# A change to a kernel

A Trainium2 kernel in raw Bass. Each change is traced through the code before it is run; then its result is given, and at the end why.

## The inputs

From the reference program:

~~~python
kernel_name = 'mk_hybrid_d2_jaxref_r8_187ce4'
~~~

The reference program's inputs, by name, type and shape:

~~~text
L0_attn_a_X: float32 [4, 512, 128]
L0_attn_a_Wq: float32 [128, 1024]
L0_attn_a_Wk: float32 [128, 256]
L0_attn_a_Wv: float32 [128, 256]
L0_attn_a_Wpost: float32 [1024, 128]
L0_attn_b_Wq: float32 [128, 256]
L0_attn_b_Wk: float32 [128, 256]
L0_attn_b_Wv: float32 [128, 128]
L0_attn_b_Wo: float32 [128, 128]
L0_attn_b_lambda_q1: float32 [8]
L0_attn_b_lambda_k1: float32 [8]
L0_attn_b_lambda_q2: float32 [8]
L0_attn_b_lambda_k2: float32 [8]
L0_attn_b_gamma: float32 [128]
L0_attn_b_beta: float32 [128]
L0_ffn_W_r: float32 [128, 128]
L0_ffn_W_k: float32 [128, 128]
L0_ffn_W_v: float32 [128, 128]
L0_ffn_mu_r: float32 [128]
L0_ffn_mu_k: float32 [128]
L1_attn_a_cpe1_w: float32 [128, 1, 3]
L1_attn_a_cpe1_b: float32 [128]
L1_attn_a_norm1_g: float32 [128]
L1_attn_a_norm1_b: float32 [128]
L1_attn_a_in_w: float32 [128, 128]
L1_attn_a_in_b: float32 [128]
L1_attn_a_actp_w: float32 [128, 128]
L1_attn_a_actp_b: float32 [128]
L1_attn_a_dwc_w: float32 [128, 1, 3]
L1_attn_a_dwc_b: float32 [128]
L1_attn_a_qk_w: float32 [128, 256]
L1_attn_a_qk_b: float32 [256]
L1_attn_a_lepe_w: float32 [128, 1, 3]
L1_attn_a_lepe_b: float32 [128]
L1_attn_a_out_w: float32 [128, 128]
L1_attn_a_out_b: float32 [128]
L1_attn_a_cpe2_w: float32 [128, 1, 3]
L1_attn_a_cpe2_b: float32 [128]
L1_attn_a_norm2_g: float32 [128]
L1_attn_a_norm2_b: float32 [128]
L1_attn_a_fc1_w: float32 [128, 512]
L1_attn_a_fc1_b: float32 [512]
L1_attn_a_fc2_w: float32 [512, 128]
L1_attn_a_fc2_b: float32 [128]
L1_attn_b_wq_w: float32 [128, 128]
L1_attn_b_wq_b: float32 [128]
L1_attn_b_wk_w: float32 [128, 128]
L1_attn_b_wk_b: float32 [128]
L1_attn_b_wv_w: float32 [128, 128]
L1_attn_b_wv_b: float32 [128]
L1_attn_b_wo_w: float32 [128, 128]
L1_attn_b_wo_b: float32 [128]
L1_ffn_w_router: float32 [128, 8]
L1_ffn_w_gating: float32 [128, 8]
L1_ffn_w_gate: float32 [8, 128, 512]
L1_ffn_w_up: float32 [8, 128, 512]
L1_ffn_w_down: float32 [8, 512, 128]
~~~

## The kernel

This version passes the check below. Parts that the changes do not touch are left out, as marked.

~~~python
from contextlib import ExitStack
import numpy as np
import concourse.bass as bass
from concourse import mybir
P = 128
C = 128
B = 4
T = 512
N = B * T
NT = N // P
TPC = T // P
HH = 4
# ... lines 13 to 29 left out
W_COLS = [
# ... lines 31 to 33 left out
    ("f_wr", 128), ("f_wk", 128), ("f_wv", 128),
# ... lines 35 to 38 left out
V_COLS = [
    "f_mur", "f_muk", "c_qb", "c_kb", "c_ob", "b_gamma", "b_beta",
    "cpe1_w0", "cpe1_w1", "cpe1_w2", "cpe1_b", "n1_g", "n1_b", "in_b", "actp_b",
    "dwc_w0", "dwc_w1", "dwc_w2", "dwc_b", "q_b", "k_b", "lepe_w0", "lepe_w1", "lepe_w2", "lepe_b",
    "out_b", "cpe2_w0", "cpe2_w1", "cpe2_w2", "cpe2_b", "n2_g", "n2_b",
# ... lines 44 to 52 left out
def build(nc, wide_w, x_in, wts, cst, vec, moe_w, stack_n, out):
    wofs, wn = offsets(W_COLS)
    kofs, kn = offsets(K_COLS)
    with ExitStack() as ctx:
# ... lines 57 to 59 left out
        def sem(name):
            if name not in sems:
                sems[name] = ctx.enter_context(nc.semaphore(name))
            return sems[name]
# ... lines 64 to 73 left out
        xn = sb("xn", [P, N])
# ... lines 75 to 77 left out
        pbuf = sb("pbuf", [P, 8, T])
# ... lines 79 to 97 left out
        ps = ctx.enter_context(nc.psum_tensor("ps", [P, 8, T], F32))
        def w(name, a=0, n=None):
            o, full = wofs[name]
            return wsb[:, o + a:o + a + (full - a if n is None else n)]
# ... lines 102 to 130 left out
        pflat = pbuf[:, :, :].rearrange("p s t -> p (s t)")
# ... lines 132 to 136 left out
        p_all = [pbuf[:, i, :] for i in range(P_SLOTS)]
# ... lines 138 to 155 left out
        def link(dve, ins):
            dchain[0] += 1
            ins.then_inc(sem("dve_chain"), 1)
            dve.wait_ge(sem("dve_chain"), dchain[0])
        def stage_end(eng, s):
            eng.drain().then_inc(sem("stage_done"), 1)
# ... lines 162 to 168 stand in the diff
                   (2, 0): arena[:, 10752:11264], (1, 3): arena[:, 11264:11776], (2, 1): sq[:, 0:T],
                   (2, 2): arena[:, 11776:12288], (2, 3): sq[:, 2 * T:3 * T], (9, 3): sq[:, 2 * T:3 * T],
                   (3, 0): arena[:, 0:T], (3, 1): arena[:, T:2 * T], (3, 2): arena[:, 2 * T:3 * T],
                   (4, 0): arena[:, 0:T], (4, 1): arena[:, T:2 * T], (4, 2): arena[:, 2 * T:3 * T]}
        def ln_at(i, c):
            return ln_order.index((i, c)) + 1
# ... lines 175 to 178 left out
            return ln_room[i, c] if (i, c) in ln_room else ch(sq, c)
        def ln_center(pe, i, c, src):
            nc.tensor.matmul(ln_banks(i, c)[0], k("center"), ch(src, c), start=True, stop=True) \
                .then_inc(sem("ln_cent"), 1)
        def ln_var(pe, i, c):
# ... lines 184 to 196 stand in the diff
        def ln_log(act, i, c, kept=False):
            act.wait_ge(sem("ln_var"), ln_at(i, c))
            nc.scalar.activation(ln_factor(i, c), ln_factor(i, c) if kept else ln_banks(i, c)[1], ACT.Ln, bias=v("eps")) \
                .then_inc(sem("ln_log"), 1)
        def ln_root(act, i, c):
            act.wait_ge(sem("ln_log"), ln_at(i, c))
            nc.scalar.activation(ln_factor(i, c), ln_factor(i, c), ACT.Exp, scale=-0.5).then_inc(sem("ln_rec"), 1)
# ... lines 204 to 215 stand in the diff
            if g:
                link(dve, last)
                last = nc.vector.tensor_scalar(ch(dst, c), ch(dst, c), v(g), v(b), ALU.mult, ALU.add)
            last.then_inc(sem("ln_out"), 1)
        def ln_dve(dve, i, dst, g=None, b=None):
            for c in range(B):
                ln_scale(dve, i, c, dst, g, b)
        def x_at(stage, c):
            return B * ("mix0", "norm", "mix1", "linear", "experts").index(stage) + c + 1
        def conv_dve(dve, dst, src, c, center, left, right, bias):
            d, s = ch(dst, c), ch(src, c)
            link(dve, nc.vector.tensor_scalar(d, s, v(center), v(bias), ALU.mult, ALU.add))
            link(dve, nc.vector.scalar_tensor_tensor(d[:, 1:T], s[:, 0:T - 1], v(left), d[:, 1:T], ALU.mult, ALU.add))
            return nc.vector.scalar_tensor_tensor(d[:, 0:T - 1], s[:, 1:T], v(right), d[:, 0:T - 1],
                                                  ALU.mult, ALU.add)
# ... lines 231 to 240 left out
            sp.wait_ge(sem("x_loaded"), 16)
            sp.wait_ge(sem("const_loaded"), 32)
        def load_pe(pe):
            pe.wait_ge(sem("x_loaded"), 16)
            pe.wait_ge(sem("const_loaded"), 32)
# ... lines 246 to 252 stand in the diff
        NGA = 16
        AT_K, AT_Q, AT_V, AT_PROJECT = 0, (2, 6), 12, 15
        NORM_AT, RECIP_U, NEGATE_U = (11, 13), 6, UNITS - 1 - LEAD_A
        def unit(u):
            p, i, j = u // PAIRS, u % PAIRS // 2, u % 2
# ... lines 258 to 280 left out
        def a_pe(pe):
# ... lines 282 to 292 left out
            def project_k(g):
                bank, done = take("k", g, 0)
                at = (g % HH) * DA
                nc.tensor.matmul(bank, wide_k[:, at:at + P], ch(xn, g // HH), start=True, stop=True).then_inc(done, 1)
            def project_q(g, p):
                bank, done = take("q", g, p)
                nc.tensor.matmul(bank, wide_q[g % HH][:, p * P:(p + 1) * P], ch(xn, g // HH), start=True, stop=True).then_inc(done, 1)
            def project_v(b, half):
                bank, done = take("v", b, half)
                for j in range(2):
                    t = b * TPC + 2 * half + j
                    last = nc.tensor.matmul(bank[:, j * HH * DA:(j + 1) * HH * DA], xn[:, t * P:(t + 1) * P],
# ... lines 305 to 327 left out
            def values(k):
                g, p, first = k // 4, k % 4 // 2, k % 2 * 2
# ... lines 330 to 332 left out
                if first == 0 and k >= 2:
                    pe.wait_ge(sem("a_oset"), k // 2)
                    pe.wait_ge(sem("a_sums"), k // 2)
                for i in (first, first + 1):
                    at = 4 * k + 2 * (i - first)
# ... lines 338 to 351 left out
            ln_pe(pe, 0, x)
            pe.wait_ge(sem("wide_loaded"), 80)
            pe.wait_ge(sem("weights_loaded"), 16)
            pe.wait_ge(sem("ln_out"), B)
# ... lines 356 to 390 left out
                    if u == AT_V and v_half(g):
                        project_v(*v_half(g))
                    if u == AT_PROJECT and g >= 1:
                        project_out(g - 1)
            values(4 * NGA - 1)
# ... lines 396 to 420 stand in the diff
            def job(*which):
                bank, n, _ = spare[which]
                act.wait_ge(sem(f"a_job{bank}"), n + 1)
                return spare_bank[bank]
            def high_k(g):
# ... lines 426 to 453 left out
            ln_act(act, 0)
# ... lines 455 to 464 left out
            for g in range(NGA):
                for u in range(UNITS):
# ... lines 467 to 483 left out
                    if u == 3 and g >= 1:
                        copy_out(g - 1, 1)
                    if u == 11:
                        copy_sums(g, 0)
                    if u == 12:
# ... lines 489 to 503 stand in the diff
                nc.vector.memset(st_b[m][DA:DA + 2, :, :], 0.0)
            for m in range(4):
                nc.vector.memset(kc[m][DA:DA + 2, 0, :], 0.0)
                last = nc.vector.memset(kc[m][DA:DA + 2, 1, :], 1.0)
            last.then_inc(sem("a_zero"), 1)
        def a_dve(dve):
# ... lines 510 to 557 left out
            def norm(g, pair):
# ... lines 559 to 565 left out
            ln_dve(dve, 0, xn)
# ... lines 567 to 581 left out
            for g in range(NGA):
                for u in range(UNITS):
# ... lines 584 to 603 left out
                    if g >= 1:
                        if u == RECIP_U:
                            recip(g - 1)
                        if u in NORM_AT:
                            norm(g - 1, NORM_AT.index(u))
            add(NGA - 2)
            mix_rates(dve)
# ... lines 611 to 623 stand in the diff
            ln_scale(dve, 1, 3, xn)
            att_b.proj_dve(dve, att_b.jobs()[:att_b.first])
            mix_shift(dve, 0, 1, 3)
        def a_pool(pool):
            nc.gpsimd.memset(ones_a, 1.0)
            for c in range(B):
                pool.wait_ge(sem("ln_out"), c + 1)
                nc.gpsimd.tensor_tensor(ch(x, c), ch(x, c), ch(xn, c), ALU.add).then_inc(sem("x_plus_n"), 1)
            def split_v(g):
# ... lines 633 to 636 left out
                src = v_wide[:, b % 2, g % HH, :, :]
                nc.gpsimd.tensor_copy(va[m][:, 0], src).then_inc(sem("a_vcopy"), 1)
                pool.wait_ge(sem("a_vcopy"), g + 1)
                nc.gpsimd.tensor_tensor(va[m][:, 1], src, va[m][:, 0], ALU.subtract).then_inc(sem("a_vset"), 1)
# ... lines 641 to 696 left out
        class Narrow:
            def __init__(self, n, ln, tensors, groups_per_batch, heads, bias, masked, before):
                self.n, self.ln, self.tensors, self.gpb = n, ln, tensors, groups_per_batch
# ... lines 700 to 704 left out
                self.first = 2 * tensors + 1
# ... lines 706 to 714 left out
            def at(self, name, count):
# ... lines 716 to 722 left out
                whole = {"ones": 1, "rows": 256, "vproj": B, "vset": B, "add": B, "proj": e.np, "hi": e.np,
# ... lines 724 to 726 left out
                         "rec": e.ng // 2, "norm": e.ng // 2, "pr": e.ng // 2}
# ... lines 728 to 737 left out
            def weights(self, g, i):
                r = (TPC * g + i) % 3
                return pbuf[:, HH * r:HH * (r + 1), :] if r < 2 else p_more
# ... lines 741 to 743 left out
            def jobs(self):
# ... lines 745 to 748 left out
                first = self.first
                if self.masked:
                    return [(kind, k, 4 if j == 0 else 6 + (j - 1) % 2, which[j - 2] if j >= first else None)
                            for j, (kind, k) in enumerate(which)]
                return [(kind, k, (0, 3, 1, 4, 2)[j] if j < first else 6 + (j - first) % 2, which[j - 2] if j >= first + 2 else None)
                        for j, (kind, k) in enumerate(which)]
            def proj_pe(self, pe, jobs):
                for kind, k, bank, before in jobs:
                    b = k if kind == "values" else self.tile(k)[0]
                    if self.masked:
                        pe.wait_ge(sem("ln_out"), ln_at(self.ln, 2 if b == 0 or bank == 6 and b < 3 else 3))
                    elif bank <= 4:
                        pe.wait_ge(sem("ln_out"), ln_at(self.ln, bank % 3))
                    else:
                        pe.wait_ge(sem("ln_out"), ln_at(*((self.ln, 3) if b == 3 else (1, 3))))
# ... lines 764 to 766 left out
                    if kind == "tile":
                        _, side, tj = self.tile(k)
                        nc.tensor.matmul(ps[:, bank, :], w(f"{self.n}_w{side}", tj * P, P), ch(xn, b), start=True,
                                         stop=True).then_inc(self.s("proj"), 1)
                    else:
                        for i in range(TPC):
                            t = TPC * b + i
                            last = nc.tensor.matmul(ps[:, bank, i * C:(i + 1) * C], xn[:, t * P:(t + 1) * P],
# ... lines 775 to 803 left out
            def mask_dve(self, dve, first, last):
                dve.wait_ge(sem("ln_out"), ln_at(self.ln, last - 1))
                nc.vector.tensor_scalar(maskrow[0:1, first * T:last * T], xn[0:1, first * T:last * T], 0.0, -3e38,
                                        ALU.is_equal, ALU.mult).then_inc(self.s("mask"), 1)
            def proj_dve(self, dve, jobs):
                for kind, k, bank, _ in jobs:
# ... lines 810 to 817 left out
                    else:
                        dve.wait_ge(self.s("vproj"), self.at("vproj", k + 1))
                        dst = v_narrow[:, TPC * k:TPC * (k + 1), :]
                        src = ps[:, bank, :].rearrange("p (i n) -> p i n", i=TPC)
                        if self.masked:
                            nc.vector.tensor_tensor(dst, src, w("c_vb").unsqueeze(1).broadcast_to([P, TPC, C]),
                                                    ALU.add).then_inc(self.s("vset"), 1)
                        else:
                            nc.vector.tensor_copy(dst, src).then_inc(self.s("vset"), 1)
# ... lines 827 to 835 left out
            def store(self, sp, idx):
# ... lines 837 to 841 left out
                for (at, part), ready in zip(blocks, ("hi", "mid", "lo")):
                    sp.wait_ge(self.s(ready), self.at(ready, idx + 1))
                    src = n_parts[self.home(idx)][:, part, :]
                    count = len(range(*at.indices(6)))
                    sp.dma_start(dst[at].rearrange("a r t -> r a t"),
                                 src.unsqueeze(1).broadcast_to([P, count, T])).then_inc(self.put(idx), 16)
# ... lines 848 to 877 left out
            def drop_mask(self, sp, first, last):
                sp.wait_ge(self.s("mask"), self.at("mask", 1 if first == 0 else 2))
                for p in range(2):
                    sp.dma_start(n_mask[first:last, p].unsqueeze(0),
                                 maskrow[0:1, first * T:last * T].rearrange("o (b t) -> o b t", t=T)) \
                        .then_inc(self.s("maskput"), 16)
                sp.wait_ge(self.s("maskput"), self.at("maskput", 32 if first == 0 else 64))
            def sp(self, sp):
# ... lines 886 to 906 left out
                def give(q):
# ... lines 908 to 911 left out
                    if q >= 1:
                        sp.wait_ge(self.s("norm"), self.at("norm", q))
# ... lines 914 to 929 left out
            def pe(self, pe, meanwhile=None):
                def take(kind, n):
# ... lines 932 to 935 left out
                    elif f == 2 * PAIRS:
                        pe.wait_ge(sem("ln_out"), ln_at(self.ln, 3))
# ... lines 938 to 980 left out
                def project(q, half):
# ... lines 982 to 984 left out
                    pe.wait_ge(self.s("norm"), self.at("norm", q + 1))
# ... lines 986 to 995 left out
                if self.masked:
                    ln_center(pe, self.ln, 3, x)
                    self.proj_pe(pe, jobs[self.first:early])
                for n in range(2 * PAIRS):
                    pass1(n)
                    if self.masked:
                        if n == 1:
                            ln_var(pe, self.ln, 3)
                        if n >= PAIRS:
                            self.proj_pe(pe, [jobs[early + n - PAIRS]])
                    else:
                        if n == 0:
                            mix_rk(pe, 0, 3)
                        if n == 2:
                            mix_v(pe, 0, 3)
                        if n == 5:
                            pe.wait_ge(sem("x_done"), x_at("mix0", 3))
                            ln_center(pe, self.ln, 3, x)
                        if n == 7:
                            ln_var(pe, self.ln, 3)
                        if n >= 1:
                            self.proj_pe(pe, [jobs[self.first + n - 1]])
# ... lines 1018 to 1031 left out
                if meanwhile:
                    meanwhile(pe)
                for half in range(2):
                    project(self.ng // 2 - 1, half)
            def act(self, act):
                def copy_out(q):
                    act.wait_ge(self.s("av"), self.at("av", TPC * (2 * q + 2)))
                    if q >= 2:
                        act.wait_ge(self.s("norm"), self.at("norm", q - 1))
# ... lines 1041 to 1053 stand in the diff
                    ln_roots(act, (self.ln, 3))
                    self.proj_act(act, jobs[11:])
                for g in range(self.ng):
                    for t in range(PAIRS):
                        n, i, p = PAIRS * g + t, t // 2, t % 2
                        act.wait_ge(self.s("t"), self.at("t", n + 1))
# ... lines 1060 to 1069 left out
            def dve(self, dve, meanwhile=None):
# ... lines 1071 to 1095 left out
                if self.masked:
                    self.proj_dve(dve, jobs[self.first:early])
                else:
                    self.scale_dve(dve)
                for n in range(2 * PAIRS):
# ... lines 1101 to 1103 left out
                    if self.masked:
                        if n == 5:
                            ln_scale(dve, self.ln, 3, xn)
# ... lines 1107 to 1109 left out
                    else:
                        if n >= 1:
                            self.proj_dve(dve, [jobs[self.first + n - 1]])
                        if n == 3:
                            mix_add(dve, 0, 3)
                        if n == 9:
                            ln_scale(dve, self.ln, 3, xn)
# ... lines 1117 to 1122 left out
                            turn(g + 1)
                        if t == 6 and g >= 2 and g % 2 == 0:
                            recip(g // 2 - 1)
                        if t == 7 and g >= 3 and (g - 1) % self.gpb == 0:
                            add((g - 1) // self.gpb - 1)
                recip(self.ng // 2 - 1)
# ... lines 1129 to 1134 stand in the diff
                                        n_parts[self.home(idx)][:, 1, :], ALU.subtract).then_inc(self.s("lo"), 1)
            def pool(self, pool):
                def norm(q):
                    pool.wait_ge(self.s("recgot"), self.at("recgot", 16 * (q + 1)))
                    if q >= 1:
                        pool.wait_ge(self.s("pr"), self.at("pr", q))
                    nc.gpsimd.tensor_tensor(onorm[:, 0, :], osum_n[:, q % 2, :], n_inv, ALU.mult) \
                        .then_inc(self.s("norm"), 1)
                def operands(g):
# ... lines 1144 to 1147 left out
                    src = v_narrow[:, TPC * b:TPC * (b + 1), :]
                    at = 16 * (g % 2)
                    if self.masked:
                        last = nc.gpsimd.tensor_copy(
                            vn[g % 4][:, :, :, at:at + D8], src[:, :, gb * HH * D8:(gb + 1) * HH * D8]
                            .rearrange("p i (h d) -> p i h d", h=HH))
                    else:
                        for j in range(2):
                            last = nc.gpsimd.tensor_copy(
                                vn[g % 4][:, :, j:HH:2, at:at + D8], src[:, :, gb * 2 * D8:(gb + 1) * 2 * D8]
# ... lines 1158 to 1175 left out
                for kind, k, _, _ in jobs[self.first if self.masked else 0:len(jobs) - PAIRS]:
# ... lines 1177 to 1185 left out
                for g in range(self.ng):
                    if g >= 3 and g % 2 == 1:
                        norm((g - 3) // 2)
# ... lines 1189 to 1191 left out
                norm(self.ng // 2 - 1)
        att_b = Narrow("b", 2, 2, 8, 2, {"q": "zero", "k": "zero"}, False, None)
        att_c = Narrow("c", 9, 1, 4, 4, {"q": "c_qb", "k": "c_kb"}, True, att_b)
        def early_norm_pe(pe):
            pe.wait_ge(att_b.s("exp"), att_b.units)
            pe.wait_ge(att_b.s("oset"), att_b.ng // 2)
# ... lines 1198 to 1208 stand in the diff
            nc.vector.tensor_tensor(ch(x, c), ch(x, c), ch(pb[0], c), ALU.add).then_inc(sem("x_done"), 1)
        def mix_banks(r, c):
            if r == 0:
# ... lines 1212 to 1264 stand in the diff
        def mix_shift(dve, r, i, c):
            dve.wait_ge(sem("ln_out"), ln_at(i, c))
            for j, (mu, name) in enumerate((("f_mur", "mix_r_in"), ("f_muk", "mix_k_in"))):
                d, s = pbuf[:, 4 * j + c, :], ch(xn, c)
                link(dve, nc.vector.tensor_scalar(d, s, v(mu), None, ALU.mult))
                nc.vector.scalar_tensor_tensor(d[:, 1:T], s[:, 0:T - 1], small[:, 24 + j:25 + j], d[:, 1:T],
                                               ALU.mult, ALU.add).then_inc(sem(name), 1)
        def mix_add(dve, r, c):
            dve.wait_ge(sem("mix_v"), B * r + c + 1)
# ... lines 1274 to 1290 stand in the diff
        TOK = pb[1]
        KT = parts_out[:, :, :, :].rearrange("p a b t -> p (a b t)").bitcast(F32)[:, 0:N]
        mats = osum[:, 0, :]
        kvs = osum[:, 1, :]
        rkv = onorm[:, 0, :]
        def sub(t, c):
            return t[:, c * P:(c + 1) * P]
# ... lines 1298 to 1305 stand in the diff
                nc.tensor.matmul(bankB[c], w("m_actp"), ch(XN, c), start=True, stop=True).then_inc(sem("l_in"), 1)
            for c in range(B):
                pe.wait_ge(sem("l_silu"), c + 1)
                nc.tensor.matmul(bankA[c], w("m_qk", P, P), ch(XI, c), start=True, stop=True).then_inc(sem("l_qk"), 1)
            for c in range(B):
# ... lines 1311 to 1346 left out
            for c in range(B):
                pe.wait_ge(sem("l_dn"), c + 1)
                nc.tensor.matmul(bankA[c], k("ident"), ch(X1, c), start=True, stop=False)
            for c in range(B):
                pe.wait_ge(sem("l_rkvset"), c + 1)
                nc.tensor.matmul(bankB[c], sub(rkv, c), ch(QF, c), start=True, stop=True).then_inc(sem("l_num"), 1)
            for c in range(B):
                pe.wait_ge(sem("l_lg"), c + 1)
# ... lines 1355 to 1361 stand in the diff
                    pe.wait_ge(sem("ln_out"), ln_at(7, c))
                else:
                    pe.wait_ge(sem("l_gelu"), n - 1)
                nc.tensor.matmul(bankA[c], w("m_fc1", f * P, P), ch(XN, c), start=True, stop=True) \
                    .then_inc(sem("l_fc1"), 1)
            def fc2(n):
                c, f = hidden(n)
                pe.wait_ge(sem("l_gelu"), n + 1)
                nc.tensor.matmul(bankB[c], w("m_fc2", f * P, P), pbuf[:, 4 * (f % 2) + c, :], start=(f == 0),
                                 stop=(f == FB - 1)).then_inc(sem("l_fc2"), 1)
            for n in range(B * FB):
# ... lines 1373 to 1375 left out
                if n == 12:
                    for c in range(2):
                        pe.wait_ge(sem("x_done"), x_at("linear", c))
                        ln_center(pe, 8, c, x)
            fc2(B * FB - 2)
            fc2(B * FB - 1)
            for c in range(2):
                ln_var(pe, 8, c)
            for c in range(2, B):
                pe.wait_ge(sem("x_done"), x_at("linear", c))
                ln_center(pe, 8, c, x)
# ... lines 1387 to 1394 stand in the diff
            for c in range(B):
                act.wait_ge(sem("l_conv"), c + 1)
                nc.scalar.activation(ch(XI, c), ch(XI, c), ACT.Silu).then_inc(sem("l_silu"), 1)
# ... lines 1398 to 1403 stand in the diff
            for c in range(B):
                act.wait_ge(sem("l_qk"), B + c + 1)
                act.wait_ge(sem("l_signs"), 1)
                nc.scalar.activation(ch(EQ, c), bankB[c], ACT.Relu, bias=less_q, scale=-1.0).then_inc(sem("l_relu"), 1)
                act.wait_ge(sem("l_relu"), c + 1)
# ... lines 1409 to 1415 left out
                act.wait_ge(sem("l_den"), c + 1)
                nc.scalar.activation(ch(XIL, c), bankA[c], ACT.Ln, bias=v("tiny")).then_inc(sem("l_dn"), 1)
            for c in range(B):
                act.wait_ge(sem("l_dn"), c + 1)
                nc.scalar.activation(ch(XIL, c), ch(XIL, c), ACT.Exp, scale=-1.0).then_inc(sem("l_inv"), 1)
# ... lines 1421 to 1427 stand in the diff
                if f >= 2:
                    act.wait_ge(sem("l_fc2"), n - 3)
                nc.scalar.activation(pbuf[:, 4 * (f % 2) + c, :], bankA[c], ACT.Gelu, bias=v(f"fc1_b{f}")) \
                    .then_inc(sem("l_gelu"), 1)
# ... lines 1432 to 1453 stand in the diff
            for c in range(B):
                dve.wait_ge(sem("l_qk"), c + 1)
                nc.vector.tensor_scalar(ch(EK, c), bankA[c], v("k_b"), 0.0, ALU.add, ALU.min).then_inc(sem("l_neg"), 1)
            for c in range(B):
                dve.wait_ge(sem("l_exp"), c + 1)
# ... lines 1459 to 1466 left out
            conv_dve(dve, XN, XI, 2, "lepe_w1", "lepe_w0", "lepe_w2", "lepe_b").then_inc(sem("l_lepe"), 1)
# ... lines 1468 to 1471 left out
            conv_dve(dve, XN, XI, 3, "lepe_w1", "lepe_w0", "lepe_w2", "lepe_b").then_inc(sem("l_lepe"), 1)
# ... lines 1473 to 1477 left out
                nc.vector.tensor_tensor(ch(XIL, c), ch(XIL, c), ch(GATE, c), ALU.mult).then_inc(sem("l_ig"), 1)
            for c in range(B):
                dve.wait_ge(sem("l_ig"), c + 1)
                dve.wait_ge(sem("l_num"), c + 1)
                nc.vector.tensor_tensor(ch(EQ, c), bankB[c], ch(XIL, c), ALU.mult).then_inc(sem("l_gated"), 1)
# ... lines 1483 to 1490 stand in the diff
                nc.vector.tensor_tensor(ch(x, c), ch(x, c), ch(X1, c), ALU.add).then_inc(sem("x_done"), 1)
            ln_dve(dve, 8, xn)
        def lin_pool(pool):
            for c in range(2):
                pool.wait_ge(sem("l_silu"), c + 1)
                pool.wait_ge(sem("l_in"), 2 * c + 2)
                d, s, t = ch(XN, c), ch(XI, c), ch(xn, c)
# ... lines 1498 to 1505 left out
            for c in range(B):
# ... lines 1507 to 1511 left out
                nc.gpsimd.tensor_tensor(ch(XN, c), ch(XN, c), ch(GATE, c), ALU.mult).then_inc(sem("l_lg"), 1)
# ... lines 1513 to 1520 left out
        gate_sb = [pbuf[:, j, :] for j in range(4)]
        hid = [pbuf[:, 4 + j, :] for j in range(4)]
# ... lines 1523 to 1530 left out
        def moe_pe(pe, r, i):
            if r == 1:
                ln_pe(pe, i, x)
            else:
                pe.wait_ge(sem("moe_split"), TPC * NGA)
            for t in range(NT):
                pe.wait_ge(sem("ln_out"), ln_at(i, t // TPC))
                last = nc.tensor.matmul(ps[:, 0, t * 2 * NE:(t + 1) * 2 * NE], xn[:, t * P:(t + 1) * P], w("e_route"),
# ... lines 1539 to 1543 left out
            def begin_attention(n):
                if n == 1:
                    pe.wait_ge(sem("x_done"), x_at("experts", 2))
                    ln_center(pe, 9, 0, x)
                if n == 2:
                    ln_center(pe, 9, 1, x)
                if n == 4:
                    ln_var(pe, 9, 0)
                if n == 5:
                    pe.wait_ge(sem("ln_kept"), 1)
                    ln_center(pe, 9, 2, x)
                if n == 7:
                    pe.wait_ge(sem("ln_kept"), 2)
                    ln_var(pe, 9, 1)
                if n == 9:
                    pe.wait_ge(sem("ln_kept"), 3)
                    ln_var(pe, 9, 2)
                if n in (15, 16, 17):
                    att_c.proj_pe(pe, att_c.jobs()[n - 15:n - 14])
            def chunk(c, fresh, begin=False):
# ... lines 1564 to 1573 left out
                for n in range(NU):
# ... lines 1575 to 1577 left out
                    product(g_bank[n % 2], 0, e, f, parts(xn[:, :])[:, at, 1], xn_rest[:, at], True, True) \
# ... lines 1579 to 1594 left out
                chunk(B - 1, False, True)
        def moe_act(act, r, i):
            if r == 1:
                ln_act(act, i)
            for s2, scale in ((0, 1.0), (1, 10.0)):
# ... lines 1600 to 1605 stand in the diff
                if n == 2:
                    ln_square(act, 9, 0)
                    keep(ch(xn, 0), ln_banks(9, 0)[0])
                if n == 3:
                    ln_square(act, 9, 1)
                if n == 5:
                    act.wait_ge(sem("ln_var"), ln_at(9, 0))
                    keep(ln_factor(9, 0), ln_banks(9, 0)[1])
                if n == 6:
                    ln_square(act, 9, 2)
                if n == 8:
# ... lines 1617 to 1622 stand in the diff
                    for c in range(3):
                        ln_root(act, 9, c)
                if n == 17:
                    for idx in range(2):
                        att_c.high(act, idx, att_c.jobs()[idx][2])
# ... lines 1628 to 1643 left out
        def moe_dve(dve, r, i):
            if r == 1:
                ln_dve(dve, i, xn)
# ... lines 1647 to 1662 left out
            def scaled(c, e):
                cc = c + B * r
                dve.wait_ge(sem(f"e_wgot{e % 2}"), (NE // 2) * 16 * cc + 16 * (e // 2) + 16)
                nc.vector.tensor_tensor(xs[e % 2], xn[:, bass.ds(c * T, T)], w_rows[e % 2], ALU.mult) \
# ... lines 1667 to 1670 left out
            def begin_attention(n):
                if n in (12, 13, 14):
                    ln_scale(dve, 9, n - 12, xn, held=n == 12)
# ... lines 1674 to 1679 left out
            def chunk(c, last, begin=False):
# ... lines 1681 to 1697 left out
                nc.vector.tensor_tensor(x[:, at], x[:, at], y_bank, ALU.add).then_inc(sem("x_done"), 1)
# ... lines 1699 to 1729 left out
        def moe_pool(pool, r, i):
            for c in range(B):
                pool.wait_ge(sem("ln_out"), ln_at(i, c))
                nc.gpsimd.tensor_tensor(ch(xn_rest, c), ch(xn, c), parts(ch(xn, c))[:, :, 1], ALU.subtract) \
# ... lines 1734 to 1801 left out
        def _(dve):
# ... lines 1803 to 1807 left out
            lin_dve(dve)
# ... lines 1809 to 1849 left out
def kernel(**inputs):
# ... lines 1851 to 1867 left out
    pack = {
# ... lines 1869 to 1874 left out
        "f_wr": a[Fp + "W_r"].T, "f_wk": a[Fp + "W_k"].T, "f_wv": a[Fp + "W_v"].T,
# ... lines 1876 to 1882 left out
    vecs = {
        "f_mur": a[Fp + "mu_r"], "f_muk": a[Fp + "mu_k"], "c_qb": narrow_vec(a[Cp + "wq_b"]),
        "c_kb": narrow_vec(a[Cp + "wk_b"]), "c_ob": a[Cp + "wo_b"], "b_gamma": a[Bp + "gamma"],
        "b_beta": a[Bp + "beta"], "n1_g": a[M + "norm1_g"], "n1_b": a[M + "norm1_b"], "in_b": a[M + "in_b"],
        "actp_b": a[M + "actp_b"], "q_b": a[M + "qk_b"][:C], "k_b": a[M + "qk_b"][C:], "out_b": a[M + "out_b"],
        "n2_g": a[M + "norm2_g"], "n2_b": a[M + "norm2_b"], "fc2_b": a[M + "fc2_b"],
# ... lines 1889 to 1912 left out
~~~

## The check

Each version is built for the chip and then run in the instruction-level simulator with its race detector on. The run must end, and the outputs must be finite and agree with the reference within bounds. A version can fail by a data race, a semaphore race, a deadlock, NaN or inf, wrong values, a read of memory that it has not written, or a refusal by the build. The simulator fills memory that was never written with NaN and refuses most reads of bytes that still belong to an earlier tile. The race detector takes semaphore waits and drains, with what follows from them, as order. Queue order serves between TensorE's matmuls and transposes, except in the row-tile case below; on another engine it does not order a compute instruction's write after an earlier compute instruction's read, whatever the distance. It also counts as data races, when nothing orders them, two engines on one PSUM bank and 32-partition quadrant, reads included; two matmuls from different row tiles of one tiling mode into one bank and quadrant; and two Pool instructions in which different Q7 cores both read or both write the same 16 partitions, the cores being counted from each operand's start partition. A wait on an engine's compute instruction covers its earlier compute instructions. Most reads of SBUF or PSUM bytes last written under another tensor's name are refused, padding included.

## Change 1, to the kernel above

~~~diff
--- before.py
+++ after.py
@@ -162,7 +162,8 @@
             eng.wait_ge(sem("stage_done"), 5 * s)
         ln_order = [(0, c) for c in range(B)] + [(1, 0), (1, 1), (1, 2), (2, 0), (2, 1), (2, 2), (1, 3), (2, 3)] + \
             [(3, 0), (3, 1), (3, 2), (4, 0), (4, 1), (4, 2), (3, 3), (4, 3)] + \
-            [(i, c) for i in range(5, 11) for c in range(B)]
+            [(5, 0), (5, 1), (5, 2), (6, 0), (5, 3), (6, 1), (6, 2), (6, 3)] + \
+            [(i, c) for i in range(7, 11) for c in range(B)]
         ln_bank = {(1, 0): (0, 3), (1, 1): (1, 4), (1, 2): (2, 5), (2, 0): (0, 3), (2, 1): (1, 4), (2, 2): (2, 5),
                    (1, 3): (6, 7), (2, 3): (5, 4), (9, 0): (6, 4), (9, 1): (7, 4), (9, 2): (6, 4), (9, 3): (5, 4)}
         ln_room = {(1, 0): arena[:, 10752:11264], (1, 1): arena[:, 11264:11776], (1, 2): arena[:, 11776:12288],
@@ -184,13 +185,12 @@
             pe.wait_ge(sem("ln_sq"), ln_at(i, c))
             nc.tensor.matmul(ln_banks(i, c)[1], k("mean"), ln_factor(i, c), start=True, stop=True) \
                 .then_inc(sem("ln_var"), 1)
-        def ln_pe(pe, i, src, src_ready=None, first=0):
-            for c in range(B):
-                if src_ready:
-                    pe.wait_ge(sem(src_ready), first + c + 1)
+        def ln_pe(pe, i, src):
+            for c in range(B):
                 ln_center(pe, i, c, src)
-            for c in range(B):
-                ln_var(pe, i, c)
+                if c >= 1:
+                    ln_var(pe, i, c - 1)
+            ln_var(pe, i, B - 1)
         def ln_square(act, i, c):
             act.wait_ge(sem("ln_cent"), ln_at(i, c))
             nc.scalar.activation(ln_factor(i, c), ln_banks(i, c)[0], ACT.Square).then_inc(sem("ln_sq"), 1)
@@ -204,12 +204,16 @@
         def ln_roots(act, *chunks):
             for i, c in chunks:
                 ln_log(act, i, c)
-            for i, c in chunks:
                 ln_root(act, i, c)
-        def ln_act(act, i):
-            for c in range(B):
-                ln_square(act, i, c)
-            ln_roots(act, *((i, c) for c in range(B)))
+        def ln_chunk(act, i, c):
+            ln_square(act, i, c)
+            ln_roots(act, (i, c))
+        def ln_act(act, i, chunks=B):
+            ln_square(act, i, 0)
+            for c in range(chunks):
+                if c + 1 < chunks:
+                    ln_square(act, i, c + 1)
+                ln_roots(act, (i, c))
         def ln_scale(dve, i, c, dst, g=None, b=None, held=False):
             dve.wait_ge(sem("ln_rec"), ln_at(i, c))
             last = nc.vector.tensor_tensor(ch(dst, c), ch(dst, c) if held else ln_banks(i, c)[0], ln_factor(i, c), ALU.mult)
@@ -246,7 +250,9 @@
             for t in range(NT):
                 nc.tensor.transpose(ps[:, t // TPC, (t % TPC) * P:(t % TPC + 1) * P], x_tok[:, t, :],
                                     k("ident")).then_inc(sem("x_turned"), 1)
+        LOGS, SIGMOID, SILU, GELU = "natural_log_exp_and_others", "sigmoid_and_others", "silu_and_others", "gelu_and_others"
         def load_act(act):
+            nc.scalar.preload_act_table_set(LOGS)
             for c in range(B):
                 act.wait_ge(sem("x_turned"), TPC * (c + 1))
                 nc.scalar.activation(ch(x, c), bankA[c], ACT.Copy)
@@ -396,25 +402,32 @@
             pe.wait_ge(sem("a_max"), UNITS * NGA)
             pe.wait_ge(sem("a_exp"), UNITS * NGA)
             pe.wait_ge(sem("a_add"), HH * 3)
-            for c in range(3):
-                ln_center(pe, 1, c, x)
+            ln_center(pe, 1, 0, x)
+            ln_center(pe, 1, 1, x)
             ln_var(pe, 1, 0)
+            ln_center(pe, 1, 2, x)
             pe.wait_ge(sem("a_oset"), 2 * NGA)
             pe.wait_ge(sem("a_sums"), 2 * NGA)
             ln_var(pe, 1, 1)
             ln_var(pe, 1, 2)
-            for c in range(3):
-                mix_rk(pe, 0, c)
+            mix_rk(pe, 0, 0)
+            mix_rk(pe, 0, 1)
+            mix_v(pe, 0, 0)
+            mix_rk(pe, 0, 2)
+            mix_v(pe, 0, 1)
             project_out(NGA - 1)
-            for c in range(3):
-                mix_v(pe, 0, c)
-            for c in range(3):
-                pe.wait_ge(sem("x_done"), x_at("mix0", c))
-                ln_center(pe, 2, c, x)
+            pe.wait_ge(sem("x_done"), x_at("mix0", 0))
+            ln_center(pe, 2, 0, x)
+            mix_v(pe, 0, 2)
+            pe.wait_ge(sem("x_done"), x_at("mix0", 1))
+            ln_center(pe, 2, 1, x)
+            ln_var(pe, 2, 0)
+            pe.wait_ge(sem("x_done"), x_at("mix0", 2))
+            ln_center(pe, 2, 2, x)
+            ln_var(pe, 2, 1)
             pe.wait_ge(sem("a_add"), NGA)
             ln_center(pe, 1, 3, x)
-            for c in range(3):
-                ln_var(pe, 2, c)
+            ln_var(pe, 2, 2)
             ln_var(pe, 1, 3)
             att_b.proj_pe(pe, att_b.jobs()[:att_b.first])
         def a_act(act):
@@ -489,15 +502,14 @@
                         copy_out(g, 0)
             copy_sums(NGA - 1, 1)
             copy_out(NGA - 1, 1)
+            ln_act(act, 1, 3)
+            nc.scalar.preload_act_table_set(SIGMOID)
             for c in range(3):
-                ln_square(act, 1, c)
-            ln_roots(act, (1, 0), (1, 1), (1, 2))
-            for c in range(3):
-                mix_gate(act, 0, c)
-            for c in range(3):
-                ln_square(act, 2, c)
-            ln_square(act, 1, 3)
-            ln_roots(act, (2, 0), (2, 1), (2, 2), (1, 3))
+                mix_square(act, 0, c)
+                mix_sigmoid(act, 0, c)
+            nc.scalar.preload_act_table_set(LOGS)
+            ln_act(act, 2, 3)
+            ln_chunk(act, 1, 3)
             att_b.proj_act(act, att_b.jobs()[:att_b.first])
         def zero_dve(dve):
             for m in range(3):
@@ -611,13 +623,12 @@
             recip(NGA - 1)
             for c in range(3):
                 ln_scale(dve, 1, c, xn)
+                mix_shift(dve, 0, 1, c)
             for pair in range(2):
                 norm(NGA - 1, pair)
-            for c in range(3):
-                mix_shift(dve, 0, 1, c)
             mix_add(dve, 0, 0)
+            mix_add(dve, 0, 1)
             add(NGA - 1)
-            mix_add(dve, 0, 1)
             mix_add(dve, 0, 2)
             for c in range(3):
                 ln_scale(dve, 2, c, xn)
@@ -1041,13 +1052,16 @@
                     nc.scalar.activation(osum_n[:, q % 2, :], n_o, ACT.Copy).then_inc(self.s("oset"), 1)
                 jobs = self.jobs()
                 if self.masked:
-                    ln_square(act, self.ln, 3)
-                    ln_roots(act, (self.ln, 3))
+                    nc.scalar.preload_act_table_set(LOGS)
+                    ln_chunk(act, self.ln, 3)
                     self.proj_act(act, jobs[self.first:])
                 else:
                     act.wait_ge(sem("lam_dot"), 1)
                     nc.scalar.activation(small[:, 18:20], small[:, 16:18], ACT.Exp).then_inc(sem("lam_exp"), 1)
-                    mix_gate(act, 0, 3)
+                    nc.scalar.preload_act_table_set(SIGMOID)
+                    mix_square(act, 0, 3)
+                    mix_sigmoid(act, 0, 3)
+                    nc.scalar.preload_act_table_set(LOGS)
                     self.proj_act(act, jobs[5:9])
                     ln_square(act, self.ln, 3)
                     self.proj_act(act, jobs[10:11])
@@ -1129,6 +1143,8 @@
                 if meanwhile:
                     meanwhile(dve)
                 add(B - 1)
+                if meanwhile:
+                    norm_add(dve, 2)
             def low(self, pool, idx):
                 pool.wait_ge(self.s("mid"), self.at("mid", idx + 1))
                 nc.gpsimd.tensor_tensor(n_parts[self.home(idx)][:, 2, :], n_rest[idx % 3],
@@ -1198,11 +1214,18 @@
             for c in range(3):
                 pe.wait_ge(att_b.s("add"), c + 1)
                 ln_center(pe, 3, c, acc_narrow)
-            for c in range(3):
-                ln_var(pe, 3, c)
+                if c >= 1:
+                    ln_var(pe, 3, c - 1)
+            ln_var(pe, 3, 2)
+            center_of(pe, "norm", 4, 0)
+            ln_var(pe, 4, 0)
         def early_norm_dve(dve):
-            for c in range(3):
-                norm_add(dve, c)
+            lin_signs(dve)
+            norm_add(dve, 0)
+            norm_add(dve, 1)
+        def center_of(pe, stage, i, c):
+            pe.wait_ge(sem("x_done"), x_at(stage, c))
+            ln_center(pe, i, c, x)
         def norm_add(dve, c):
             ln_scale(dve, 3, c, pb[0], "b_gamma", "b_beta")
             dve.wait_ge(sem("ln_out"), ln_at(3, c))
@@ -1212,53 +1235,82 @@
                 return (ps[:, c, :], ps[:, 3 + c, :]) if c < 3 else (ps[:, 5, :], ps[:, 4, :])
             return bankA[c], bankB[c]
         def mix_rk(pe, r, c):
-            pe.wait_ge(sem("mix_r_in"), B * r + c + 1)
-            nc.tensor.matmul(mix_banks(r, c)[0], w("f_wr"), pbuf[:, c, :], start=True, stop=True).then_inc(sem("mix_r"), 1)
             pe.wait_ge(sem("mix_k_in"), B * r + c + 1)
             nc.tensor.matmul(mix_banks(r, c)[1], w("f_wk"), pbuf[:, 4 + c, :], start=True, stop=True) \
                 .then_inc(sem("mix_k"), 1)
+            pe.wait_ge(sem("mix_r_in"), B * r + c + 1)
+            nc.tensor.matmul(mix_banks(r, c)[0], w("f_wr"), pbuf[:, c, :], start=True, stop=True).then_inc(sem("mix_r"), 1)
         def mix_v(pe, r, c):
             pe.wait_ge(sem("mix_sq"), B * r + c + 1)
             nc.tensor.matmul(mix_banks(r, c)[1], w("f_wv"), pbuf[:, 4 + c, :], start=True, stop=True) \
                 .then_inc(sem("mix_v"), 1)
         def mix_pe(pe):
-            for c in range(3):
-                pe.wait_ge(sem("x_done"), x_at("norm", c))
-                ln_center(pe, 4, c, x)
+            center_of(pe, "norm", 4, 1)
+            center_of(pe, "norm", 4, 2)
+            ln_var(pe, 4, 1)
             pe.wait_ge(att_b.s("add"), B)
             ln_center(pe, 3, 3, acc_narrow)
-            for c in range(3):
-                ln_var(pe, 4, c)
+            ln_var(pe, 4, 2)
             ln_var(pe, 3, 3)
-            for c in range(3):
-                mix_rk(pe, 1, c)
-            pe.wait_ge(sem("x_done"), x_at("norm", 3))
-            ln_center(pe, 4, 3, x)
-            for c in range(3):
-                mix_v(pe, 1, c)
+            mix_rk(pe, 1, 0)
+            mix_rk(pe, 1, 1)
+            mix_v(pe, 1, 0)
+            center_of(pe, "norm", 4, 3)
+            mix_v(pe, 1, 1)
+            mix_rk(pe, 1, 2)
             ln_var(pe, 4, 3)
+            center_of(pe, "mix1", 5, 0)
+            center_of(pe, "mix1", 5, 1)
+            mix_v(pe, 1, 2)
+            ln_var(pe, 5, 0)
+            ln_var(pe, 5, 1)
+            center_of(pe, "mix1", 5, 2)
             mix_rk(pe, 1, 3)
+            ln_var(pe, 5, 2)
             mix_v(pe, 1, 3)
-        def mix_gate(act, r, c):
-            act.wait_ge(sem("mix_r"), B * r + c + 1)
-            nc.scalar.activation(pbuf[:, c, :], mix_banks(r, c)[0], ACT.Sigmoid).then_inc(sem("mix_sig"), 1)
+            for i, c in ((6, 0), (5, 3), (6, 1), (6, 2), (6, 3)):
+                if i == 5:
+                    center_of(pe, "mix1", 5, c)
+                else:
+                    pe.wait_ge(sem("l_x1"), c + 1)
+                    ln_center(pe, 6, c, X1)
+                ln_var(pe, i, c)
+        def mix_square(act, r, c):
             act.wait_ge(sem("mix_k"), B * r + c + 1)
             nc.scalar.activation(pbuf[:, 4 + c, :], mix_banks(r, c)[1], ACT.Relu).then_inc(sem("mix_relu"), 1)
             act.wait_ge(sem("mix_relu"), B * r + c + 1)
             nc.scalar.activation(pbuf[:, 4 + c, :], pbuf[:, 4 + c, :], ACT.Square).then_inc(sem("mix_sq"), 1)
+        def mix_sigmoid(act, r, c):
+            act.wait_ge(sem("mix_r"), B * r + c + 1)
+            nc.scalar.activation(pbuf[:, c, :], mix_banks(r, c)[0], ACT.Sigmoid).then_inc(sem("mix_sig"), 1)
         def mix_act(act):
-            for c in range(3):
-                ln_square(act, 3, c)
-            ln_roots(act, (3, 0), (3, 1), (3, 2))
-            for c in range(3):
-                ln_square(act, 4, c)
+            ln_act(act, 3, 3)
+            ln_chunk(act, 4, 0)
+            ln_square(act, 4, 1)
+            ln_square(act, 4, 2)
+            ln_roots(act, (4, 1))
             ln_square(act, 3, 3)
-            ln_roots(act, (4, 0), (4, 1), (4, 2), (3, 3))
-            for c in range(3):
-                mix_gate(act, 1, c)
+            ln_roots(act, (4, 2), (3, 3))
+            nc.scalar.preload_act_table_set(SIGMOID)
+            for c in range(2):
+                mix_square(act, 1, c)
+                mix_sigmoid(act, 1, c)
             ln_square(act, 4, 3)
+            mix_square(act, 1, 2)
+            mix_sigmoid(act, 1, 2)
+            nc.scalar.preload_act_table_set(LOGS)
             ln_roots(act, (4, 3))
-            mix_gate(act, 1, 3)
+            ln_square(act, 5, 0)
+            ln_square(act, 5, 1)
+            ln_roots(act, (5, 0), (5, 1))
+            ln_square(act, 5, 2)
+            mix_square(act, 1, 3)
+            nc.scalar.preload_act_table_set(SIGMOID)
+            mix_sigmoid(act, 1, 3)
+            nc.scalar.preload_act_table_set(LOGS)
+            ln_roots(act, (5, 2))
+            for i, c in ((6, 0), (5, 3), (6, 1), (6, 2), (6, 3)):
+                ln_chunk(act, i, c)
         def mix_rates(dve):
             for j, mu in enumerate(("f_mur", "f_muk")):
                 link(dve, nc.vector.tensor_scalar(small[:, 24 + j:25 + j], v(mu), -1.0, 1.0, ALU.mult, ALU.add))
@@ -1274,17 +1326,30 @@
             dve.wait_ge(sem("mix_sig"), B * r + c + 1)
             link(dve, nc.vector.tensor_tensor(pbuf[:, c, :], pbuf[:, c, :], mix_banks(r, c)[1], ALU.mult))
             nc.vector.tensor_tensor(ch(x, c), ch(x, c), pbuf[:, c, :], ALU.add).then_inc(sem("x_done"), 1)
+        def conv1(dve, c):
+            ln_scale(dve, 5, c, xn)
+            dve.wait_ge(sem("ln_out"), ln_at(5, c))
+            conv_dve(dve, X1, xn, c, "cpe1_w1", "cpe1_w0", "cpe1_w2", "cpe1_b").then_inc(sem("l_x1"), 1)
         def mix_dve(dve):
-            for c in range(3):
+            for c in range(2):
                 ln_scale(dve, 4, c, xn)
+                mix_shift(dve, 1, 4, c)
             norm_add(dve, 3)
-            for c in range(3):
-                mix_shift(dve, 1, 4, c)
-            for c in range(3):
-                mix_add(dve, 1, c)
+            ln_scale(dve, 4, 2, xn)
+            mix_shift(dve, 1, 4, 2)
+            mix_add(dve, 1, 0)
+            mix_add(dve, 1, 1)
+            mix_add(dve, 1, 2)
             ln_scale(dve, 4, 3, xn)
             mix_shift(dve, 1, 4, 3)
+            conv1(dve, 0)
             mix_add(dve, 1, 3)
+            conv1(dve, 1)
+            conv1(dve, 2)
+            ln_scale(dve, 6, 0, XN, "n1_g", "n1_b")
+            conv1(dve, 3)
+            for c in range(1, B):
+                ln_scale(dve, 6, c, XN, "n1_g", "n1_b")
         X1, XN, XIL, GATE, XI, QF = tmp
         EQ, EK = ub
         KF = pb[0]
@@ -1298,8 +1363,6 @@
         def hidden(n):
             return 2 * (n // (2 * FB)) + n % 2, n % (2 * FB) // 2
         def lin_pe(pe):
-            ln_pe(pe, 5, x, "x_done", x_at("mix1", 0) - 1)
-            ln_pe(pe, 6, X1, "l_x1")
             for c in range(B):
                 pe.wait_ge(sem("ln_out"), ln_at(6, c))
                 nc.tensor.matmul(bankA[c], w("m_in"), ch(XN, c), start=True, stop=True).then_inc(sem("l_in"), 1)
@@ -1355,7 +1418,10 @@
                 nc.tensor.matmul(bankA[c], w("m_out"), ch(XN, c), start=False, stop=False)
                 pe.wait_ge(sem("l_gated"), c + 1)
                 nc.tensor.matmul(bankA[c], w("m_out"), ch(EQ, c), start=False, stop=True).then_inc(sem("l_out"), 1)
-            ln_pe(pe, 7, X1, "l_x3")
+            for c in range(B):
+                pe.wait_ge(sem("l_x3"), c + 1)
+                ln_center(pe, 7, c, X1)
+                ln_var(pe, 7, c)
             def fc1(n):
                 c, f = hidden(n)
                 if f == 0:
@@ -1387,8 +1453,7 @@
             for c in range(2, B):
                 ln_var(pe, 8, c)
         def lin_act(act):
-            ln_act(act, 5)
-            ln_act(act, 6)
+            nc.scalar.preload_act_table_set(SILU)
             for c in range(B):
                 act.wait_ge(sem("l_in"), 2 * c + 1)
                 nc.scalar.activation(ch(XIL, c), bankA[c], ACT.Identity, bias=v("in_b")).then_inc(sem("l_xil"), 1)
@@ -1398,6 +1463,7 @@
             for c in range(B):
                 act.wait_ge(sem("l_in"), 2 * c + 2)
                 nc.scalar.activation(ch(GATE, c), bankB[c], ACT.Silu, bias=v("actp_b")).then_inc(sem("l_silu"), 1)
+            nc.scalar.preload_act_table_set(LOGS)
             for c in range(B):
                 act.wait_ge(sem("l_neg"), c + 1)
                 nc.scalar.activation(ch(EK, c), ch(EK, c), ACT.Exp).then_inc(sem("l_exp"), 1)
@@ -1421,7 +1487,9 @@
             for c in range(B):
                 act.wait_ge(sem("l_out"), c + 1)
                 nc.scalar.activation(ch(EK, c), bankA[c], ACT.Identity, bias=v("out_b")).then_inc(sem("l_xo"), 1)
-            ln_act(act, 7)
+            for c in range(B):
+                ln_chunk(act, 7, c)
+            nc.scalar.preload_act_table_set(GELU)
             for n in range(B * FB):
                 c, f = hidden(n)
                 act.wait_ge(sem("l_fc1"), n + 1)
@@ -1432,22 +1500,19 @@
                 if n == 13:
                     for c in range(2):
                         ln_square(act, 8, c)
-            for c in range(2, B):
-                ln_square(act, 8, c)
-            ln_roots(act, *((8, c) for c in range(B)))
+            nc.scalar.preload_act_table_set(LOGS)
+            ln_roots(act, (8, 0), (8, 1))
+            ln_square(act, 8, 2)
+            ln_square(act, 8, 3)
+            ln_roots(act, (8, 2), (8, 3))
         less_q, more_q, more_k = (small[:, 34 + j:35 + j] for j in range(3))
-        def lin_dve(dve):
+        def lin_signs(dve):
             link(dve, nc.vector.tensor_scalar(v("cpe1_w1"), v("cpe1_w1"), 1.0, None, ALU.add))
             link(dve, nc.vector.tensor_scalar(v("cpe2_w1"), v("cpe2_w1"), 1.0, None, ALU.add))
             link(dve, nc.vector.tensor_scalar(more_q, v("q_b"), 1.0, None, ALU.add))
             link(dve, nc.vector.tensor_scalar(more_k, v("k_b"), 1.0, None, ALU.add))
             nc.vector.tensor_scalar(less_q, v("q_b"), -1.0, None, ALU.mult).then_inc(sem("l_signs"), 1)
-            ln_dve(dve, 5, xn)
-            for c in range(B):
-                dve.wait_ge(sem("ln_out"), ln_at(5, c))
-                conv_dve(dve, X1, xn, c, "cpe1_w1", "cpe1_w0", "cpe1_w2", "cpe1_b").then_inc(sem("l_x1"), 1)
-            dve.wait_ge(sem("l_x1"), B)
-            ln_dve(dve, 6, XN, "n1_g", "n1_b")
+        def lin_dve(dve):
             for c in range(B):
                 dve.wait_ge(sem("l_xil"), c + 1)
                 conv_dve(dve, XI, XIL, c, "dwc_w1", "dwc_w0", "dwc_w2", "dwc_b").then_inc(sem("l_conv"), 1)
@@ -1483,8 +1548,8 @@
             for c in range(B):
                 dve.wait_ge(sem("l_xo"), c + 1)
                 conv_dve(dve, X1, EK, c, "cpe2_w1", "cpe2_w0", "cpe2_w2", "cpe2_b").then_inc(sem("l_x3"), 1)
+            ln_dve(dve, 7, XN, "n2_g", "n2_b")
             dve.wait_ge(sem("l_x3"), B)
-            ln_dve(dve, 7, XN, "n2_g", "n2_b")
             for c in range(B):
                 dve.wait_ge(sem("l_fc2"), 2 * FB * (c // 2 + 1) - 1 + c % 2)
                 link(dve, nc.vector.scalar_tensor_tensor(ch(X1, c), bankB[c], v("fc2_b"), ch(X1, c), ALU.add, ALU.add))
@@ -1600,6 +1665,7 @@
                 act.wait_ge(sem("e_cent"), r + 1)
                 nc.scalar.activation(route4[:, :, s2, :], route4[:, :, s2, :], ACT.Exp, scale=scale) \
                     .then_inc(sem("e_rexp"), 1)
+            nc.scalar.preload_act_table_set(SILU)
             def keep(dst, src):
                 nc.scalar.activation(dst, src, ACT.Copy).then_inc(sem("ln_kept"), 1)
             def begin_attention(n):
@@ -1617,6 +1683,7 @@
                     act.wait_ge(sem("ln_var"), ln_at(9, 1))
                     keep(ln_factor(9, 1), ln_banks(9, 1)[1])
                 if n == 11:
+                    nc.scalar.preload_act_table_set(LOGS)
                     act.wait_ge(sem("ln_kept"), 3)
                     for c in range(3):
                         ln_log(act, 9, c, c < 2)
~~~

### Trace

1. The hunks, in order.
 - `ln_order`: entries for LN 5 and 6 are interleaved. The earlier entries, up to `(3, 3), (4, 3)`, stay.
 - `ln_pe`: the variance matmul trails the center by one chunk, and the `src_ready` arguments go.
 - `ln_roots`, `ln_chunk`, `ln_act`: log and root run per chunk (`ln_log`, `ln_rec`).
 - `load_act`: set names and a table preload.
 - End of `a_pe`, `a_act` and `a_dve`: LN 1, mix0 and LN 2 are interleaved (banks 0-7, `pbuf`).
 - `Narrow.act`: preloads, and `mix_gate` is split into square then sigmoid. `Narrow.dve`: `norm_add(dve, 2)` follows `add(B - 1)`.
 - `early_norm_pe`/`early_norm_dve`: center and variance of (4,0) are added, and `lin_signs` moves here.
 - `mix_rk`: k goes before r. `mix_pe`, `mix_act`, `mix_dve`: new order, and LN 5 and LN 6 move in with `conv1`.
 - `lin_*`: LN 5 and 6 are removed, LN 7 runs per chunk, preloads are added.
 - `moe_act`: preloads.

2. Positions in the new `ln_order`:
 - (0,0..3) = 1-4
 - (1,0..2) = 5-7, (2,0..2) = 8-10, (1,3) = 11, (2,3) = 12
 - (3,0..2) = 13-15, (4,0) = 16, (4,1) = 17, (4,2) = 18, (3,3) = 19, (4,3) = 20
 - (5,0..2) = 21-23, (6,0) = 24, (5,3) = 25, (6,1..3) = 26-28.
 Every `ln_*` semaphore but `ln_kept` counts in this order, so each engine must issue its chunks in it.

3. End of stage a. PE centers: (1,0), (1,1), (1,2), (2,0), (2,1), (2,2), (1,3). Variances: (1,0), (1,1), (1,2), (2,0), (2,1), (2,2), (1,3). Both follow the order. ACT: `ln_act(act, 1, 3)` squares (1,0), (1,1), roots (1,0), squares (1,2), and so on. PE has centered (1,1) before `ln_var(pe, 1, 0)`, so the second square is not blocked.

4. Can PE and DVE block each other in mix0? `project_out(NGA - 1)` needs the norms, which DVE issues before `mix_add(dve, 0, 0)`. Center (2,0) waits for `mix_add` 0, which needs `mix_v` 0, issued earlier on PE. `mix_add(dve, 0, 2)` follows `add(NGA - 1)`, which needs `project_out`, already issued, and `mix_v(pe, 0, 2)` precedes PE's wait for x_done of chunk 2. No cycle.

5. Bank reuse there: center (2,0) writes bank 0, last read by the sigmoid, and variance (2,0) writes bank 3, last read by `mix_add`. Both reads come before `x_done` of chunk 0, since `mix_add` waits on `mix_sig`. PE waits on that `x_done`. Closed by `pe.wait_ge(sem("x_done"), x_at("mix0", 0))`.

6. `mix_rk` with k first: for (0,3), bank 4 is written after `mix_k_in` reaches 4, which DVE raises after `proj_dve` of the first jobs. Bank 5 comes later still, after both waits. `mix_square` waits on `mix_k` and `mix_sigmoid` on `mix_r`, each with its own count. The (0,3) waits are all met.

7. Early norm. `lin_signs` writes `small[:, 34:37]` and two vector columns. Some other uses of those small columns are left out. PE centers (3,0..2), then `center_of(pe, "norm", 4, 0)` waits for x_done of `norm_add` 0, which DVE runs in `early_norm_dve`, before `add(B - 1)`. ACT supplies `ln_rec` 13 from `ln_act(act, 3, 3)`. The factor `arena[:, 0:T]` is shared by (3,0) and (4,0): the square of (4,0) waits for `ln_cent` 16, raised after DVE finished reading factor (3,0). Closed.

8. `norm_add(dve, 2)` after `add(B - 1)`: PE issues the last projections after `meanwhile(pe)`, which needs only `norm_add` 0. It then centers (4,1) and (4,2). DVE's `add(B - 1)` is met by those projections, then `norm_add` 2 runs. After it `ln_out` is 15.

9. `mix_pe` centers: (4,1), (4,2), (3,3), (4,3), (5,0), (5,1), (5,2), (6,0), (5,3), (6,1), (6,2), (6,3). Variances: (4,1), (4,2), (3,3), (4,3), (5,0), (5,1), (5,2), (6,0), (5,3), … Both match step 2. ACT roots: (3,0..2), (4,0), (4,1), (4,2), (3,3), (4,3), … match too.

10. `mix_dve`: does the order of `ln_out` match? DVE issues `ln_scale(dve, 4, c, xn)` with `mix_shift` for c = 0, 1, then `norm_add(dve, 3)`, then `ln_scale(dve, 4, 2, xn)`. Count before: 15.
 - `ln_scale(4,0)` makes 16; `mix_shift` waits for 16. Met.
 - `ln_scale(4,1)` makes 17; the wait for 17 is met.
 - `norm_add(dve, 3)` calls `ln_scale(dve, 3, 3, …)`, which waits for `ln_rec` ≥ 19. Is that reachable? ACT runs `ln_roots(act, (4, 2), (3, 3))`, needing `ln_var` 18 and 19 from PE. PE's centers and variances of (4,2) and (3,3) need x_done of norm chunk 2, `ln_sq` 18 and 19, and `att_b.s("add")` = B, none of which waits on this DVE point. Reached.
 - That scale raises `ln_out` once, on its final `last.then_inc(sem("ln_out"), 1)`, to 18.
 - The next line is `dve.wait_ge(sem("ln_out"), ln_at(3, c))` with c = 3, so 19. The value is 18.

11. Could anything else supply the nineteenth increment? The printed increment of `ln_out` stands in `ln_scale`, called with the `dve` engine only; printed pool and PE code only waits on it, and printed SP code does not name it. The next one, `ln_scale(dve, 4, 2, xn)`, sits behind the blocked wait on the same instruction stream. The old code scaled (4,0), (4,1), (4,2) to 18, then (3,3) to 19, so its wait was met. The count from step 2 is confirmed against `(4, 0), (4, 1), (4, 2), (3, 3), (4, 3)`, unchanged in the diff. VectorE waits for ever.

12. Who follows? PE issues `mix_rk(pe, 1, 0)`, `mix_rk(pe, 1, 1)` and `mix_v(pe, 1, 0)`, then waits at `center_of(pe, "norm", 4, 3)` for x_done of `norm_add` 3, which never arrives. ACT stops at the square of (4,3). The whole kernel stalls.

13. Remaining places. LN 5 and 6 on DVE: (5,0), (5,1), (5,2), (6,0), (5,3), (6,1..3), matching the order. `lin_act`: Identity and Silu under SILU, Exp and Ln under LOGS. The Trainium skill's page "ScalarE: Activation LUTs" says exp and ln share `natural_log_exp_and_others` and cheap functions are in every set, so the LOGS phases are consistent. The placement of `tmp`, which holds X1 and XN, is left out.

14. Weighing: the self-block of step 10 is met on every schedule, in mix1, with values 18 against 19. Steps 3 to 9 show no race before it. Unseen aliases of `pbuf` and `small` leave only a minor possibility of an earlier race report. The forecast is that the run stops with VectorE waiting for `ln_out` ≥ 19.

Verdict before the run: it deadlocks (chance of passing: 2 in 100).

### Result

The version deadlocked.

~~~text
DeadlockException: Deadlock detected!
simulate(): machine quiescent with 58 timeline(s) still parked — deadlock:
  core 0 I-17235: parked on SemWait { wait: SyncWait { sync_type: semaphore, id: 233, ant_name: Some("x_done"), wait_mode: sem_ge_imm, wait_value: Some(8), wait_reg: None }, receive_overhead_ns: 29 }
  core 0 I-2506: parked on SemWait { wait: SyncWait { sync_type: semaphore, id: 168, ant_name: Some("l_silu"), wait_mode: sem_ge_imm, wait_value: Some(1), wait_reg: None }, receive_overhead_ns: 8 }
  core 0 I-5216: parked on SemWait { wait: SyncWait { sync_type: semaphore, id: 177, ant_name: Some("ln_cent"), wait_mode: sem_ge_imm, wait_value: Some(20), wait_reg: None }, receive_overhead_ns: 8 }
[cut]
~~~

## Trying a fix

Step 10 found this fault. The message's `x_done` at 8 is PE in `center_of(pe, "norm", 4, 3)`, `ln_cent` at 20 is ACT squaring (4,3), `l_silu` at 1 is `lin_pool`. VectorE's own line is not in the printed part; the message is cut.

~~~diff
--- before.py
+++ after.py
@@ -1335,7 +1335,7 @@
                 ln_scale(dve, 4, c, xn)
                 mix_shift(dve, 1, 4, c)
-            norm_add(dve, 3)
             ln_scale(dve, 4, 2, xn)
             mix_shift(dve, 1, 4, 2)
+            norm_add(dve, 3)
             mix_add(dve, 1, 0)
             mix_add(dve, 1, 1)
~~~

VectorE now scales (4,2) as number 18 and (3,3) as 19, matching `ln_order`, PE and ACT. `norm_add(dve, 3)` still precedes every `mix_add` of mix1, so `x_done` reaches 8 in order. Nothing PE or ACT does before (4,2) needs it. The later chain through LN 5, LN 6 and LN 7 recounts cleanly. The remaining risk is a race in buffers left out, such as `tmp`, which `conv1` now writes earlier. Chance of passing: 80 in 100.

The patched version passed the check.

The pass confirms the cause: with (4,2) scaled before (3,3), the run ends. The patch, which was not run on a chip, cures the fault and adds no wait. It gives up a little of the change's order: the add of norm chunk 3 now stands behind both the scale and the shift of (4,2). Moving (3,3) ahead of (4,2) in `ln_order` would also need PE and ACT reordered.

## Why change 1 failed

The rule comes from the code: a count of `ln_out` stands for a chunk only if VectorE scales the chunks in `ln_order`, and a wait cannot be met by an increment queued behind it on the same engine. Before the change, all three scales of (4,0) to (4,2) stood ahead of `norm_add(dve, 3)`. A chip would hang too (not run there); the Trainium skill's page "Debugging Trainium Hangs" names unsatisfiable semaphore waits as a usual cause.

The trace in hindsight. The forecast was right. Step 10 decided it, step 11 ruled out another source among the printed lines, and step 12 predicted two of the printed waits, that of PE and that of ScalarE.

Step 7 left some other uses of the `small` columns open, and step 13 the placement of `tmp`; those lines are left out. The pass of the patched version, which keeps these parts, settles those doubts for the simulator check. The trace named no second fault, and the run of the patched version showed none.

To carry over. When a change reorders work counted by one shared semaphore, list the increments in the new issue order beside the order table, and check each wait whose own engine supplies the increments: all it needs must be issued before it.
